# A change to a kernel

A Trainium2 kernel in raw Bass. Each change is traced through the code before it is run; then its result is given, and at the end why.

## The kernel

This version passes the check below. Parts that the changes do not touch are left out, as marked.

~~~python
from contextlib import ExitStack
import concourse.bass as bass
from concourse import mybir
F32 = mybir.dt.float32
F16 = mybir.dt.float16
I32 = mybir.dt.int32
U32 = mybir.dt.uint32
ALU = mybir.AluOpType
ACT = mybir.ActivationFunctionType
# ... lines 10 to 16 stand in the diff
GROUP = 4
class Lane:
    def __init__(self, sem):
        self.sem, self.value = sem, 0
    def add(self, by):
        self.value += by
        return (self, self.value)
class Queue:
    def __init__(self, lane):
        self.steps, self.lane, self.seen = [], lane, {}
    def put(self, issue, after=(), lane=None, by=1):
        waits = []
        for other, value in after:
            if self.seen.get(id(other), 0) < value:
                self.seen[id(other)] = value
                waits.append((other.sem, value))
        lane = lane or self.lane
        self.steps.append((waits, issue, lane.sem, by))
        return lane.add(by)
    def dma(self, lane, out, in_, after=()):
        return self.put(lambda e: e.dma_start(out, in_), after, lane, 16)
    def wait(self, event):
        self.steps.append(([(event[0].sem, event[1])], None, None, 0))
    def run(self, engine):
        for waits, issue, sem, by in self.steps:
            for other, value in waits:
                engine.wait_ge(other, value)
            if issue is not None:
                issue(engine).then_inc(sem, by)
def gnn_moe_kernel(nc, x, src, dst, w_root, w_neigh, b_gnn, rw1, rb1, rw2, rb2,
                   ew1, eb1, ew2, eb2, ew3, eb3, out):
    N, D = x.shape
    E = src.shape[0]
    NE, _, HID = ew1.shape
    RH = rw1.shape[1]
    KD = D // P
    KH = HID // P
    NB = -(-N // P)
    LAST = N - (NB - 1) * P
    FULL, TAIL = divmod(E, P)
    T = FULL + (TAIL > 0)
    NT = (E + NB * (P - 1)) // P
    TJ = -(-NT // P)
    W1 = D + 2
    W2 = 2 * D
    CODE = 256
    with ExitStack() as ctx:
        def sb(name, shape, dt=F32):
            return ctx.enter_context(nc.sbuf_tensor(name, shape, dt))
        def lane(name):
            return Lane(ctx.enter_context(nc.semaphore(name)))
        xn_table = nc.dram_tensor("xn_table", [NB * P, D], F32, kind="Internal").ap()
        h_table = nc.dram_tensor("h_table", [NB * P, D], F32, kind="Internal").ap()
        edge_list = nc.dram_tensor("edge_list", [P * NT, 1], F32, kind="Internal").ap()
        block_of = nc.dram_tensor("block_of", [1, P * TJ], I32, kind="Internal").ap()
        node = sb("node", [P, NB, D])
        big = sb("big", [P, NB * W2])
        rank = big[:, 0:NB * T // 2 + 1].bitcast(F16)[:, 0:NB * T].rearrange("p (b t) -> p b t", b=NB)
# ... lines 75 to 81 stand in the diff
        place = edges[:, 3 * T:4 * T]
        scratch = big[:, NB * T // 2 + 1:]
        bucket_i = scratch[:, 0:T].bitcast(I32)
# ... lines 85 to 93 stand in the diff
        ones = sb("ones", [P, P])
        idx = sb("idx", [P, NT], U32)
        local = sb("local", [P, NT])
        totals = sb("totals", [P, NB])
        base = sb("base", [P, NB])
        small = sb("small", [P, 8, NB])
        small_i = sb("small_i", [P, 2, NB], I32)
        seg = sb("seg", [P, TJ])
        seg_k = sb("seg_k", [P, TJ])
        seg_i = sb("seg_i", [P, TJ], I32)
        offs = sb("offs", [1, P * TJ], I32)
        stats = sb("stats", [P, NB, 6])
        mv = sb("mv", [P, NB, 2])
        rstd = sb("rstd", [P, NB])
        nsc = sb("nsc", [P, 3, NB])
        deg = sb("deg", [P, NB])
        rden = sb("rden", [P, NB])
        wg = sb("wg", [P, 2 * KD, D])
        bg = sb("bg", [1, D])
        tmp = sb("tmp", [P, 2, 2 * D])
        lhs = sb("lhs", [P, 2, 2 * KD * P])
        ps = [ctx.enter_context(nc.psum_tensor(f"ps{i}", [P, 512], F32)) for i in range(8)]
        pe, dve, act, pool, sp = (Queue(lane(f"s_{n}")) for n in ("pe", "dve", "act", "pool", "sp"))
        m_src = dve.put(lambda e: e.memset(src_i[:, FULL:T], NB * P))
        m_dst = dve.put(lambda e: e.memset(dst_i[:, FULL:T], 0))
        l_edges = lane("l_edges")
        for t, a in ((src_i, src), (dst_i, dst)):
            got_edges = sp.dma(l_edges, t[:, 0:FULL], a[0:P * FULL].rearrange("(p t) -> p t", p=P))
# ... lines 122 to 131 left out
        got_wg = sp.dma(l_w, bg[:, :], b_gnn.rearrange("(a n) -> a n", a=1))
        c_iota = pool.put(lambda e: e.iota(iota[:, :], [[1, P]], base=0, channel_multiplier=0,
# ... lines 134 to 139 left out
        c_id = pool.put(lambda e: e.affine_select(out=ident[:, :], in_=ident[:, :], compare_op=ALU.not_equal,
# ... lines 141 to 178 left out
        for b in range(NB):
            v_h = dve.put(lambda e, b=b: e.tensor_scalar(hot_h[b % 2], bucket_h, float(b), None, ALU.is_equal),
                          after=[v_scan[NB - 1]])
            if b == 0:
                v_place = dve.put(lambda e: e.scalar_tensor_tensor(place, rank[:, 0, :], base[:, 0:1], hot_h[0],
                                                                   ALU.add, ALU.mult), after=[v_h, v_base])
                continue
            v_t = dve.put(lambda e, b=b: e.scalar_tensor_tensor(term, rank[:, b, :], base[:, b:b + 1], hot_h[b % 2],
                                                                ALU.add, ALU.mult), after=[v_h, v_place])
            v_place = dve.put(lambda e: e.tensor_tensor(place, place, term, ALU.add), after=[v_t])
        place_i = bucket_i
        part_i = scratch[:, 2 * T:3 * T].bitcast(I32)
# ... lines 191 to 193 left out
        addr = edges[:, 0:T].bitcast(U32)
        v_addr = dve.put(lambda e: e.scalar_tensor_tensor(addr, part_i, float(NT), place_i, ALU.mult, ALU.add),
                         after=[v])
        assert TJ * NB <= 4 * D and 5 * T <= NB * (W2 - T // 2) - NB
        seen = tmp[:, :, :].rearrange("p a n -> p (a n)")[:, 0:TJ * NB].rearrange("p (j b) -> p j b", b=NB)
        v = dve.put(lambda e: e.tensor_tensor(seen, end_f.unsqueeze(1).to_broadcast([P, TJ, NB]),
                                              seg_k[:, :].unsqueeze(2).to_broadcast([P, TJ, NB]), ALU.is_le),
                    after=[v_end, c_segk])
        v = dve.put(lambda e: e.tensor_reduce(seg[:, :], seen, AX_X, ALU.add), after=[v])
        v = dve.put(lambda e: e.tensor_scalar(seg[:, :], seg[:, :], float(NB - 1), None, ALU.min), after=[v])
        v_seg = dve.put(lambda e: e.tensor_scalar(seg_i[:, :], seg[:, :], float(W2), None, ALU.mult), after=[v])
        l_seg = lane("l_seg")
        seg_out = sp.dma(l_seg, block_of.rearrange("a (p j) -> p (a j)", p=P), seg_i[:, :], after=[v_seg])
        got_offs = sp.dma(l_seg, offs[:, :], block_of, after=[seg_out])
        l_scatter = lane("l_scatter")
        for t in range(T):
            n = P if t < FULL else TAIL
# ... lines 211 to 237 stand in the diff
        ci = edges[:, NT:2 * NT].bitcast(I32)
        cl = edges[:, 2 * NT:3 * NT].bitcast(I32)
        v = dve.put(lambda e: e.tensor_copy(ci, coded), after=[listed, v_place])
# ... lines 241 to 249 stand in the diff
                    off = e.value_load(offs[0:1, k:k + 1], min_val=0, max_val=(NB - 1) * W2)
                    block = acc[:, bass.ds(off, width)]
                    return e.tensor_tensor(block, ps[k % BANKS][:, 0:width], block, ALU.add)
# ... lines 253 to 351 stand in the diff
        r1 = carve([KD, RH]).rearrange("p (k n) -> p k n", k=KD)
# ... lines 353 to 517 stand in the diff
        @block.sync
        def _(e):
            sp.run(e)
        @block.tensor
        def _(e):
            pe.run(e)
        @block.vector
        def _(e):
            dve.run(e)
        @block.scalar
        def _(e):
            act.run(e)
        @block.gpsimd
        def _(e):
# ... lines 532 to 535 left out
def kernel(**inputs):
# ... lines 537 to 541 left out
    for name in _INS:
        a = np.ascontiguousarray(inputs[name])
        arrays[f"in_{name}"] = a
        args.append(nc.dram_tensor(f"in_{name}", a.shape, mybir.dt.from_np(a.dtype), kind="ExternalInput").ap())
    args.append(nc.dram_tensor("result", arrays["in_x"].shape, F32, kind="ExternalOutput").ap())
    gnn_moe_kernel(nc, *args)
    done = run_bass_kernel_spmd(nc, [arrays], core_ids=[0])
    return done.results[0]["result"]
~~~

## The check

Each version is built for the chip and then run in the instruction-level simulator with its race detector on. The run must end, and the outputs must be finite and agree with the reference within bounds. A version can fail by a data race, a semaphore race, a deadlock, NaN or inf, wrong values, a read of memory that it has not written, or a refusal by the build. The simulator fills memory that was never written with NaN and refuses most reads of bytes that still belong to an earlier tile. The race detector takes semaphore waits and drains, with what follows from them, as order. Queue order serves between TensorE's matmuls and transposes, except in the row-tile case below; on another engine it does not order a compute instruction's write after an earlier compute instruction's read, whatever the distance. It also counts as data races, when nothing orders them, two engines on one PSUM bank and 32-partition quadrant, reads included; two matmuls from different row tiles of one tiling mode into one bank and quadrant; and two Pool instructions in which different Q7 cores both read or both write the same 16 partitions, the cores being counted from each operand's start partition. A wait on an engine's compute instruction covers its earlier compute instructions. Most reads of SBUF or PSUM bytes last written under another tensor's name are refused, padding included.

## Change 1, to the kernel above

~~~diff
--- before.py
+++ after.py
@@ -10,7 +10,8 @@
 AX_X = mybir.AxisListType.X
 P = 128
 EPS = 1e-5
-RING = 6
+SQUARES = 6
+HOTS = 6
 BANKS = 4
 LAG = 2
 TOP_PAD = 8
@@ -75,7 +76,9 @@
         acc = big[:, :]
         xnT = big[:, 0:NB * D].rearrange("p (b k m) -> p b k m", b=NB, k=KD)
         spare = big[:, NB * D:]
-        edges = sb("edges", [P, 4 * T])
+        SLOTS = 24
+        arena = sb("arena", [P, SLOTS * W1 + 2 * D])
+        edges = arena[:, 0:4 * T]
         src_i = edges[:, 0:T].bitcast(I32)
         dst_i = edges[:, T:2 * T].bitcast(I32)
         code = edges[:, 2 * T:3 * T]
@@ -85,9 +88,9 @@
         bucket_h = scratch[:, T:2 * T].bitcast(F16)[:, 0:T]
         hot_h = [scratch[:, (2 + i) * T:(3 + i) * T].bitcast(F16)[:, 0:T] for i in range(2)]
         term = scratch[:, 4 * T:5 * T]
-        work = sb("work", [P, RING * W2])
-        rows = work[:, :].rearrange("p (r w) -> p r w", r=RING)
-        hot = sb("hot", [P, RING, P])
+        rows1 = arena[:, 0:SLOTS * W1].rearrange("p (r w) -> p r w", w=W1)
+        rows2 = arena[:, 0:SLOTS * D].rearrange("p (r w) -> p r w", w=D)
+        hot = sb("hot", [P, HOTS, P])
         iota = sb("iota", [P, P])
         ident = sb("ident", [P, P])
         below = sb("below", [P, P])
@@ -211,27 +214,48 @@
             scattered = pool.put(lambda e, t=t, n=n: e.indirect_dma_start(
                 out=edge_list, out_offset=bass.IndirectOffsetOnAxis(ap=addr[0:n, t:t + 1], axis=0),
                 in_=code[0:n, t:t + 1], in_offset=None), after=[v_addr, list_zeroed], lane=l_scatter, by=16)
-        def layer_norm_scales(stat_events):
-            var, root, quot = nsc[:, 0, :], nsc[:, 1, :], nsc[:, 2, :]
-            v0 = dve.put(lambda e: e.tensor_scalar(var, mv[:, :, 1], EPS, None, ALU.add), after=stat_events)
+        def layer_norm_scales(stat_events, b0=0, n=NB):
+            var, root, quot = (nsc[:, i, b0:b0 + n] for i in range(3))
+            v0 = dve.put(lambda e: e.tensor_scalar(var, mv[:, b0:b0 + n, 1], EPS, None, ALU.add), after=stat_events)
             a0 = act.put(lambda e: e.activation(root, var, ACT.Sqrt), after=[v0])
             v1 = dve.put(lambda e: e.reciprocal(quot, root), after=[a0])
             v1 = dve.put(lambda e: e.tensor_tensor(quot, quot, var, ALU.mult), after=[v1])
             v1 = dve.put(lambda e: e.tensor_tensor(root, root, quot, ALU.add), after=[v1])
             v1 = dve.put(lambda e: e.tensor_scalar(root, root, 0.5, None, ALU.mult), after=[v1])
-            return dve.put(lambda e: e.reciprocal(rstd[:, :], root), after=[v1])
+            return dve.put(lambda e: e.reciprocal(rstd[:, b0:b0 + n], root), after=[v1])
         stat = [dve.put(lambda e, b=b: e.bn_stats(stats[:, b, :], node[:, b, :]), after=[got_x]) for b in range(NB)]
         v = [dve.put(lambda e, b=b: e.bn_aggr(mv[:, b, :], stats[:, b, :]), after=[stat[b]]) for b in range(NB)]
         v_rstd = layer_norm_scales(v)
         l_tab = lane("l_tab")
         CH = 7
+        xn_at = {}
+        def root_product(b):
+            for j in range(KD):
+                pe.put(lambda e, b=b, j=j: e.matmul(ps[6 + b % 2][:, 0:D], lhs[:, b % 2, j * P:(j + 1) * P],
+                                                    wg[:, j, :], start=(j == 0), stop=False),
+                       after=[moved[b], got_wg] + ([r_at[b - 2]] if b >= 2 else []))
+            prod[b] = pe.put(lambda e, b=b: e.matmul(ps[6 + b % 2][:, 0:D], ones[0:1, :], bg[:, :],
+                                                     start=False, stop=True))
+            r_at[b] = act.put(lambda e, b=b: e.activation(node[:, b, :], ps[6 + b % 2][:, 0:D], ACT.Copy),
+                              after=[prod[b], xn_written])
         for b in range(NB):
-            v_xn = dve.put(lambda e, b=b: e.tensor_scalar(node[:, b, :], node[:, b, :], mv[:, b, 0:1], rstd[:, b:b + 1],
+            xn_at[b] = v_xn = dve.put(lambda e, b=b: e.tensor_scalar(node[:, b, :], node[:, b, :], mv[:, b, 0:1], rstd[:, b:b + 1],
                                                           ALU.subtract, ALU.mult), after=[v_rstd])
             if b % CH == CH - 1 or b == NB - 1:
                 b0 = b - b % CH
                 xn_written = sp.dma(l_tab, xn_table[b0 * P:(b + 1) * P, :].rearrange("(b p) d -> p b d", p=P),
                                     node[:, b0:b + 1, :], after=[v_xn])
+        turned, moved, prod, r_at = {}, {}, {}, {}
+        for b in range(NB):
+            for j in range(KD):
+                turned[b] = pe.put(lambda e, b=b, j=j: e.transpose(ps[4 + b % 2][:, j * P:(j + 1) * P],
+                                                                   node[:, b, j * P:(j + 1) * P], ident[:, :]),
+                                   after=[xn_at[b], c_id] + ([moved[b - 2]] if b >= 2 else []))
+            moved[b] = act.put(lambda e, b=b: e.activation(lhs[:, b % 2, 0:D], ps[4 + b % 2][:, 0:D], ACT.Copy),
+                               after=[turned[b]] + ([prod[b - 2]] if b >= 2 else []))
+            if b:
+                root_product(b - 1)
+        root_product(NB - 1)
         l_list = lane("l_list")
         coded = edges[:, 0:NT]
         listed = sp.dma(l_list, coded, list_rows, after=[scattered])
@@ -241,9 +265,10 @@
         dve.put(lambda e: e.tensor_scalar(cl, ci, CODE - 1, None, ALU.bitwise_and), after=[v])
         v_idx = dve.put(lambda e: e.tensor_scalar(idx[:, :], ci.bitcast(U32), 8, None, ALU.logical_shift_right))
         v_local = dve.put(lambda e: e.tensor_scalar(local[:, :], cl, -1.0, None, ALU.add), after=[v_idx])
-        l_row = [lane(f"l_row{i}") for i in range(RING)]
+        l_row = [lane(f"l_row{i}") for i in range(SLOTS)]
         def edge_pass(table, table_written, width, first, square):
             ready = dve.put(lambda e: e.memset(acc, 0.0), after=first + [scattered])
+            ring = SLOTS - SQUARES if square else SLOTS
             hot_at, got, squared, summed, added = {}, {}, {}, {}, {}
             def add(k):
                 def issue(e):
@@ -253,99 +278,124 @@
                 added[k] = dve.put(issue, after=[summed[k], added.get(k - 1, ready), got_offs])
             for k in range(NT + LAG):
                 if k < NT:
-                    free = [summed[k - RING]] if k >= RING else list(first)
-                    got[k] = pool.put(lambda e, k=k: e.indirect_dma_start(
-                        out=rows[:, k % RING, 0:D], out_offset=None, in_=table,
+                    def free(depth):
+                        return [summed[k - depth]] if k >= depth else list(first)
+                    slot, sq = k % ring, ring + k % SQUARES
+                    row = rows2[:, slot, :] if square else rows1[:, slot, 0:D]
+                    got[k] = pool.put(lambda e, k=k, row=row: e.indirect_dma_start(
+                        out=row, out_offset=None, in_=table,
                         in_offset=bass.IndirectOffsetOnAxis(ap=idx[:, k:k + 1], axis=0)),
-                        after=[v_idx, table_written] + free, lane=l_row[k % RING], by=16)
+                        after=[v_idx, table_written] + free(ring), lane=l_row[slot], by=16)
                     hot_at[k] = dve.put(lambda e, k=k: e.tensor_scalar(
-                        hot[:, k % RING, :], iota[:, :], local[:, k:k + 1], None, ALU.is_equal),
-                        after=[v_local, c_iota] + free)
+                        hot[:, k % HOTS, :], iota[:, :], local[:, k:k + 1], None, ALU.is_equal),
+                        after=[v_local, c_iota] + free(HOTS))
                     need = [got[k], hot_at[k]]
+                    moving, total = rows1[:, slot, :], ps[k % BANKS][:, 0:width]
                     if square:
-                        squared[k] = act.put(lambda e, k=k: e.activation(
-                            rows[:, k % RING, D:W2], rows[:, k % RING, 0:D], ACT.Square),
-                            after=[got[k]] + free)
+                        squared[k] = act.put(lambda e, row=row, sq=sq: e.activation(rows2[:, sq, :], row, ACT.Square),
+                                             after=[got[k]] + free(SQUARES))
                         need.append(squared[k])
+                        moving = rows2[:, slot:sq + 1:sq - slot, :]
+                        total = total.rearrange("p (a w) -> p a w", a=2)
                     need += [added[k - BANKS]] if k >= BANKS else list(first)
-                    summed[k] = pe.put(lambda e, k=k: e.matmul(
-                        ps[k % BANKS][:, 0:width], hot[:, k % RING, :], rows[:, k % RING, 0:width],
-                        start=True, stop=True), after=need)
+                    summed[k] = pe.put(lambda e, k=k, moving=moving, total=total: e.matmul(
+                        total, hot[:, k % HOTS, :], moving, start=True, stop=True), after=need)
                 if k >= LAG:
                     add(k - LAG)
             return added[NT - 1]
-        v_one = dve.put(lambda e: e.memset(rows[:, :, D:W1], 1.0), after=[v_addr, v_local])
-        sums1 = edge_pass(xn_table, xn_written, W1, [v_one], False)
+        v_one = dve.put(lambda e: e.memset(rows1[:, :, D:W1], 1.0), after=[v_addr, v_local])
+        sums1 = edge_pass(xn_table, xn_written, W1, [v_one, r_at[NB - 1]], False)
         by_block = acc.rearrange("p (b w) -> p b w", w=W2)
         v_deg = dve.put(lambda e: e.tensor_copy(deg[:, :], by_block[:, :, D]), after=[sums1])
         v = dve.put(lambda e: e.tensor_scalar(rden[:, :], deg[:, :], 1.0, None, ALU.max), after=[v_deg])
         v_rden = dve.put(lambda e: e.reciprocal(rden[:, :], rden[:, :]), after=[v])
-        turned, moved, prod, h_at, h_written = {}, {}, {}, {}, None
-        for b in range(NB):
-            v_mean = dve.put(lambda e, b=b: e.tensor_scalar(tmp[:, b % 2, 0:D], by_block[:, b, 0:D], rden[:, b:b + 1],
-                                                            None, ALU.mult),
-                             after=[v_rden] + ([turned[b - 2]] if b >= 2 else []))
-            for j in range(2 * KD):
-                a = node[:, b, j * P:(j + 1) * P] if j < KD else tmp[:, b % 2, (j - KD) * P:(j - KD + 1) * P]
-                turned[b] = pe.put(lambda e, b=b, j=j, a=a: e.transpose(ps[4 + b % 2][:, j * P:(j + 1) * P], a,
-                                                                        ident[:, :]),
-                                   after=[v_mean, c_id] + ([moved[b - 2]] if b >= 2 else []))
-            moved[b] = act.put(lambda e, b=b: e.activation(lhs[:, b % 2, :], ps[4 + b % 2][:, :], ACT.Copy),
-                               after=[turned[b]] + ([prod[b - 2]] if b >= 2 else []))
-            for j in range(2 * KD):
-                pe.put(lambda e, b=b, j=j: e.matmul(ps[6 + b % 2][:, 0:D], lhs[:, b % 2, j * P:(j + 1) * P],
-                                                    wg[:, j, :], start=(j == 0), stop=False),
-                       after=[moved[b], got_wg] + ([h_at[b - 2]] if b >= 2 else []))
-            prod[b] = pe.put(lambda e, b=b: e.matmul(ps[6 + b % 2][:, 0:D], ones[0:1, :], bg[:, :],
-                                                     start=False, stop=True))
-            h_at[b] = dve.put(lambda e, b=b: e.tensor_scalar(node[:, b, :], ps[6 + b % 2][:, 0:D], 0.0, None, ALU.max),
-                              after=[prod[b]])
+        turned, moved, prod, h_at, v_mean, h_written = {}, {}, {}, {}, {}, None
+        HD = 3
+        mean = arena[:, 0:HD * D].rearrange("p (r d) -> p r d", d=D)
+        left = arena[:, HD * D:2 * HD * D].rearrange("p (r d) -> p r d", d=D)
+        pre = arena[:, 2 * HD * D:3 * HD * D].rearrange("p (r d) -> p r d", d=D)
+        def neighbour_product(b):
+            nonlocal h_written
+            for j in range(KD):
+                prod[b] = pe.put(lambda e, b=b, j=j: e.matmul(
+                    ps[HD + b % HD][:, 0:D], left[:, b % HD, j * P:(j + 1) * P], wg[:, KD + j, :],
+                    start=(j == 0), stop=(j == KD - 1)), after=[moved[b]] + ([h_at[b - HD]] if b >= HD else []))
+            v_pre = dve.put(lambda e, b=b: e.tensor_tensor(pre[:, b % HD, :], ps[HD + b % HD][:, 0:D],
+                                                           node[:, b, :], ALU.add),
+                            after=[prod[b], r_at[NB - 1]] + ([h_at[b - HD]] if b >= HD else []))
+            h_at[b] = act.put(lambda e, b=b: e.activation(node[:, b, :], pre[:, b % HD, :], ACT.Relu),
+                              after=[v_pre])
             if b % CH == CH - 1 or b == NB - 1:
                 b0 = b - b % CH
                 h_written = sp.dma(l_tab, h_table[b0 * P:(b + 1) * P, :].rearrange("(b p) d -> p b d", p=P),
                                    node[:, b0:b + 1, :], after=[h_at[b], xn_written])
-        sums2 = edge_pass(h_table, h_written, W2, [h_at[NB - 1], prod[NB - 1], turned[NB - 1]], True)
+        for b in range(NB + 1):
+            if b < NB:
+                v_mean[b] = dve.put(lambda e, b=b: e.tensor_scalar(
+                    mean[:, b % HD, :], by_block[:, b, 0:D], rden[:, b:b + 1], None, ALU.mult),
+                    after=[v_rden] + ([turned[b - HD]] if b >= HD else []))
+                for j in range(KD):
+                    turned[b] = pe.put(lambda e, b=b, j=j: e.transpose(
+                        ps[b % HD][:, j * P:(j + 1) * P], mean[:, b % HD, j * P:(j + 1) * P], ident[:, :]),
+                        after=[v_mean[b]] + ([moved[b - HD]] if b >= HD else [sums1]))
+                moved[b] = act.put(lambda e, b=b: e.activation(left[:, b % HD, :], ps[b % HD][:, 0:D], ACT.Copy),
+                                   after=[turned[b], sums1] + ([prod[b - HD]] if b >= HD else []))
+            if b:
+                neighbour_product(b - 1)
+        sums2 = edge_pass(h_table, h_written, W2, [h_at[NB - 1], prod[NB - 1]], True)
         sq = acc.rearrange("p (b w) -> p b w", w=W2)
+        XG = 7
         l_xr = [lane("l_xr0"), lane("l_xr1")]
-        XG = RING
-        xr = work[:, :].rearrange("p (h r d) -> p h r d", h=2, r=XG)
-        used = {}
-        x1_at, tanh_at = {}, {}
-        for b in range(NB):
-            g, r = divmod(b, XG)
-            if r == 0:
-                nb = min(XG, NB - b)
-                full = min(nb, NB - 1 - b)
-                wait_for = [sums2] + ([used[g - 2]] if g >= 2 else [])
+        xr = arena[:, 0:2 * XG * D].rearrange("p (h r d) -> p h r d", h=2, r=XG)
+        XD = 4
+        mid = arena[:, 2 * XG * D:2 * XG * D + 2 * XD * D].rearrange("p (r a d) -> p r a d", a=2, d=D)
+        used, x1_at, tanh_at, prod_at, got_xr, stat = {}, {}, {}, {}, {}, {}
+        def finish_x1(b):
+            g, i = divmod(b, XG)
+            hd, t1 = mid[:, b % XD, 0, :], mid[:, b % XD, 1, :]
+            v = dve.put(lambda e: e.tensor_tensor(t1, t1, sq[:, b, D:W2], ALU.add), after=[prod_at[b]])
+            tanh_at[b] = act.put(lambda e: e.activation(hd, t1, ACT.Tanh, scale=rden[:, b:b + 1]), after=[v])
+            if b:
+                add_x(b - 1)
+        def add_x(b):
+            g, i = divmod(b, XG)
+            used[g] = x1_at[b] = pool.put(lambda e: e.tensor_tensor(
+                node[:, b, :], mid[:, b % XD, 0, :], xr[:, g % 2, i, :], ALU.add),
+                after=[tanh_at[b], got_xr[g], prod_at[b]])
+            stat[b] = dve.put(lambda e: e.bn_stats(stats[:, b, :], node[:, b, :]), after=[x1_at[b]])
+        for g in range(-(-NB // XG)):
+            b, nb = g * XG, min(XG, NB - g * XG)
+            full = min(nb, NB - 1 - b)
+            def reload(g=g, b=b, nb=nb, full=full):
+                wait_for = [used[g - 2]] if g >= 2 else [sums2]
                 if full:
-                    got = sp.dma(l_xr[g % 2], xr[:, g % 2, 0:full, :],
-                                 x[b * P:(b + full) * P, :].rearrange("(b p) d -> p b d", p=P), after=wait_for)
+                    got_xr[g] = sp.dma(l_xr[g % 2], xr[:, g % 2, 0:full, :],
+                                       x[b * P:(b + full) * P, :].rearrange("(b p) d -> p b d", p=P), after=wait_for)
                 if full < nb:
-                    zr = dve.put(lambda e, g=g, full=full: e.memset(xr[:, g % 2, full, :], 0.0), after=wait_for)
-                    got = sp.dma(l_xr[g % 2], xr[0:LAST, g % 2, full, :], x[(NB - 1) * P:N, :], after=[zr])
-            hd, t1 = tmp[:, b % 2, 0:D], tmp[:, b % 2, D:2 * D]
-            a_hd = act.put(lambda e, b=b, hd=hd: e.activation(hd, node[:, b, :], ACT.Copy, scale=deg[:, b:b + 1]),
-                           after=[sums2, h_at[NB - 1]] + ([x1_at[b - 2]] if b >= 2 else []))
-            v = dve.put(lambda e, b=b, hd=hd, t1=t1: e.scalar_tensor_tensor(t1, sq[:, b, 0:D], -2.0, hd, ALU.mult, ALU.add),
-                        after=[a_hd])
-            v = dve.put(lambda e, b=b, t1=t1: e.tensor_tensor(t1, t1, node[:, b, :], ALU.mult), after=[v])
-            v = dve.put(lambda e, b=b, t1=t1: e.tensor_tensor(t1, t1, sq[:, b, D:W2], ALU.add), after=[v])
-            tanh_at[b] = act.put(lambda e, b=b, hd=hd, t1=t1: e.activation(hd, t1, ACT.Tanh, scale=rden[:, b:b + 1]),
-                                 after=[v])
-            x1_at[b] = dve.put(lambda e, b=b, g=g, r=r, hd=hd: e.tensor_tensor(node[:, b, :], hd, xr[:, g % 2, r, :],
-                                                                              ALU.add), after=[tanh_at[b], got])
-            used[g] = x1_at[b]
-            stat[b] = dve.put(lambda e, b=b: e.bn_stats(stats[:, b, :], node[:, b, :]), after=[x1_at[b]])
-        free = spare
+                    zr = pool.put(lambda e: e.memset(xr[:, g % 2, full, :], 0.0), after=wait_for)
+                    got_xr[g] = sp.dma(l_xr[g % 2], xr[0:LAST, g % 2, full, :], x[(NB - 1) * P:N, :], after=[zr])
+            reload()
+            for b in range(b, b + nb):
+                hd, t1 = mid[:, b % XD, 0, :], mid[:, b % XD, 1, :]
+                a_hd = act.put(lambda e, b=b, hd=hd: e.activation(hd, node[:, b, :], ACT.Copy, scale=deg[:, b:b + 1]),
+                               after=[sums2, h_at[NB - 1]] + ([x1_at[b - XD]] if b >= XD else []))
+                v = dve.put(lambda e, b=b, hd=hd, t1=t1: e.scalar_tensor_tensor(
+                    t1, sq[:, b, 0:D], -2.0, hd, ALU.mult, ALU.add),
+                    after=[a_hd] + ([tanh_at[b - XD]] if b >= XD else []))
+                p_ = pool.put(lambda e, b=b, t1=t1: e.tensor_tensor(t1, t1, node[:, b, :], ALU.mult), after=[v])
+                prod_at[b] = p_
+                if b >= 1:
+                    finish_x1(b - 1)
+        finish_x1(NB - 1)
+        add_x(NB - 1)
         at = 0
         def carve(shape):
             nonlocal at
             n = 1
-            for s in shape:
-                n *= s
-            got = free[:, at:at + n]
+            for d in shape:
+                n *= d
             at += n
-            return got
+            return big[:, at - n:at]
         e1 = carve([NE, KD, HID]).rearrange("p (e k n) -> p e k n", e=NE, k=KD)
         e2 = carve([NE, KH, HID]).rearrange("p (e k n) -> p e k n", e=NE, k=KH)
         e3 = carve([NE, KH, D]).rearrange("p (e k n) -> p e k n", e=NE, k=KH)
@@ -353,165 +403,205 @@
         r2 = carve([NE])
         NBR = 2 * NE * KH + 1
         bias_rows = carve([P])[0:NBR, :]
+        row_b2 = carve([NE])[0:1, :]
+        row_b3 = carve([D])[0:NE, :]
+        loaded = -(-at // W2)
         bias_cols = carve([NBR])
         b1 = bias_cols[:, 0:NE * KH].rearrange("p (e k) -> p e k", e=NE)
         b2 = bias_cols[:, NE * KH:2 * NE * KH].rearrange("p (e k) -> p e k", e=NE)
         br1 = bias_cols[:, 2 * NE * KH:NBR]
-        logits = carve([NB, TOP_PAD]).rearrange("p (b n) -> p b n", b=NB)
-        top = carve([NB, TOP_PAD]).rearrange("p (b n) -> p b n", b=NB)
-        top_i = carve([NB, TOP_PAD]).rearrange("p (b n) -> p b n", b=NB)
-        gate = carve([NB, TOP_PAD]).rearrange("p (b n) -> p b n", b=NB)
-        pick = carve([NB, TOP_PAD]).rearrange("p (b n) -> p b n", b=NB)
-        row_b2 = carve([NE])[0:1, :]
-        row_b3 = carve([D])[0:NE, :]
+        wide = [P, GROUP, TOP_PAD]
+        def carve_small():
+            return carve(wide[1:]).rearrange("p (b n) -> p b n", b=GROUP)
+        logits = carve_small()
+        top, top_i, pick = carve_small(), carve_small(), carve_small()
+        gates = [carve_small(), carve_small()]
+        scal = carve([8, GROUP]).rearrange("p (a b) -> p a b", a=8)
         gateT = carve([GROUP * P])
-        assert at <= NB * (W2 - D)
-        h1 = edges[:, 0:KH * GROUP * P].rearrange("p (k m) -> p k m", k=KH)
-        h2 = edges[:, KH * GROUP * P:2 * KH * GROUP * P].rearrange("p (k m) -> p k m", k=KH)
+        xnT = [carve([GROUP, KD, P]).rearrange("p (b k m) -> p b k m", b=GROUP, k=KD) for _ in range(2)]
+        rh = carve([GROUP * P])
+        h1 = carve([KH, GROUP * P]).rearrange("p (k m) -> p k m", k=KH)
+        h2 = carve([KH, GROUP * P]).rearrange("p (k m) -> p k m", k=KH)
+        xn = [carve([GROUP, D]).rearrange("p (b d) -> p b d", b=GROUP) for _ in range(2)]
+        assert at <= NB * W2
         done1 = x1_at[NB - 1]
         l_ew = lane("l_ew")
-        for k_out, a in ((e1, ew1), (e2, ew2), (e3, ew3)):
-            sp.dma(l_ew, k_out, a.rearrange("e (k p) n -> p e k n", p=P), after=[done1])
-        sp.dma(l_ew, r1, rw1.rearrange("(k p) n -> p k n", p=P))
+        clear = [x1_at[loaded]]
+        sp.dma(l_ew, r1, rw1.rearrange("(k p) n -> p k n", p=P), after=clear)
         sp.dma(l_ew, r2, rw2)
         sp.dma(l_ew, bias_rows[0:NE * KH, :], eb1.rearrange("e (k p) -> (e k) p", p=P))
         sp.dma(l_ew, bias_rows[NE * KH:2 * NE * KH, :], eb2.rearrange("e (k p) -> (e k) p", p=P))
         sp.dma(l_ew, bias_rows[2 * NE * KH:NBR, :], rb1.rearrange("(a n) -> a n", a=1))
         sp.dma(l_ew, row_b2, rb2.rearrange("(a n) -> a n", a=1))
-        got_ew = sp.dma(l_ew, row_b3, eb3)
+        sp.dma(l_ew, row_b3, eb3)
+        for k_out, a in ((e1, ew1), (e2, ew2), (e3, ew3)):
+            got_ew = sp.dma(l_ew, k_out, a.rearrange("e (k p) n -> p e k n", p=P))
         t_bias = pe.put(lambda e: e.transpose(ps[7][:, 0:NBR], bias_rows, ident[0:NBR, 0:NBR]),
-                        after=[got_ew, h_at[NB - 1]])
-        got_bias = act.put(lambda e: e.activation(bias_cols, ps[7][:, 0:NBR], ACT.Copy), after=[t_bias])
+                        after=[got_ew, sums2])
+        got_bias = act.put(lambda e: e.activation(bias_cols, ps[7][:, 0:NBR], ACT.Copy), after=[t_bias, done1])
         v_lpad = dve.put(lambda e: e.memset(logits, -1e30), after=[done1])
-        v = [dve.put(lambda e, b=b: e.bn_aggr(mv[:, b, :], stats[:, b, :]), after=[stat[b]]) for b in range(NB)]
-        v_rstd = layer_norm_scales(v)
-        turned2, moved2, rh_ps, rh_at, log_at, log_ps = {}, {}, {}, {}, {}, {}
         groups = [range(g, min(g + GROUP, NB)) for g in range(0, NB, GROUP)]
-        for g, blocks in enumerate(groups):
+        xn_at, turned, moved, rh_at, log_ps, gate_at, gate_read, pick_read, xnT_read, gts_read = ({} for _ in range(10))
+        def scales(g):
+            blocks = groups[g]
             b0, n = blocks[0], len(blocks)
             for b in blocks:
-                v_xn = dve.put(lambda e, b=b: e.tensor_scalar(tmp[:, b % 2, 0:D], node[:, b, :], mv[:, b, 0:1],
-                                                              rstd[:, b:b + 1], ALU.subtract, ALU.mult),
-                               after=[v_rstd, done1] + ([turned2[b - 2]] if b >= 2 else []))
+                v = dve.put(lambda e, b=b: e.bn_aggr(mv[:, b, :], stats[:, b, :]), after=[stat[b]])
+            v_rstd = layer_norm_scales([v], b0, n)
+            for i, b in enumerate(blocks):
+                xn_at[g] = dve.put(lambda e, i=i, b=b: e.tensor_scalar(
+                    xn[g % 2][:, i, :], node[:, b, :], mv[:, b, 0:1], rstd[:, b:b + 1], ALU.subtract, ALU.mult),
+                    after=[v_rstd, done1] + ([turned[g - 2]] if g >= 2 else []))
+        def turn(g):
+            n = len(groups[g])
+            for j in range(0, n, 2):
+                bank, m = ps[6 + j // 2], min(2, n - j)
+                clear = ([gate_at[g - 1]] if g else [got_bias]) if j == 0 else ([gts_read[g - 2]] if g >= 2 else [])
+                for i in range(m):
+                    for k in range(KD):
+                        at = (i * KD + k) * P
+                        turned[g] = pe.put(lambda e, i=i, j=j, k=k, at=at, bank=bank: e.transpose(
+                            bank[:, at:at + P], xn[g % 2][:, j + i, k * P:(k + 1) * P], ident[:, :]),
+                            after=[xn_at[g]] + clear)
+                moved[g] = act.put(lambda e, j=j, m=m, bank=bank: e.activation(
+                    xnT[g % 2][:, j:j + m, :, :].rearrange("p b k m -> p (b k m)"), bank[:, 0:m * D], ACT.Copy),
+                    after=[turned[g], done1] + ([xnT_read[g - 2]] if g >= 2 else []))
+        def route(g):
+            n = len(groups[g])
+            for k in range(KD):
+                t = pe.put(lambda e, k=k: e.matmul(ps[7][:, 0:n * P], r1[:, k, :], xnT[g % 2][:, 0:n, k, :],
+                                                   start=(k == 0), stop=(k == KD - 1)),
+                           after=[moved[g], got_bias] + ([gts_read[g - 2]] if g >= 2 else []))
+            rh_at[g] = act.put(lambda e: e.activation(rh[:, 0:n * P], ps[7][:, 0:n * P], ACT.Relu, bias=br1),
+                               after=[t, done1, got_bias] + ([log_ps[g - 1]] if g else []))
+        def choose(g):
+            n = len(groups[g])
+            for i in range(n):
+                pe.put(lambda e, i=i: e.matmul(ps[6][:, i * TOP_PAD:i * TOP_PAD + NE], rh[:, i * P:(i + 1) * P], r2,
+                                               start=True, stop=False), after=[rh_at[g], moved[g]])
+                log_ps[g] = pe.put(lambda e, i=i: e.matmul(ps[6][:, i * TOP_PAD:i * TOP_PAD + NE], ones[0:1, :],
+                                                           row_b2, start=False, stop=True))
+            v = dve.put(lambda e: e.tensor_copy(
+                logits[:, 0:n, 0:NE],
+                ps[6][:, 0:n * TOP_PAD].rearrange("p (i m) -> p i m", m=TOP_PAD)[:, :, 0:NE]),
+                after=[log_ps[g], v_lpad])
+            top_u = top_i.bitcast(U32)
+            for i in range(n):
+                v_t = dve.put(lambda e, i=i: e.max(top[:, i, :], logits[:, i, :]), after=[v])
+            for i in range(n):
+                v_t = dve.put(lambda e, i=i: e.max_index(top_u[:, i, :], top[:, i, :], logits[:, i, :]), after=[v_t])
+            shape = [P, n, TOP_PAD]
+            pk, gt = pick[:, 0:n, :], gates[g % 2][:, 0:n, :]
+            s_sum, s_p1, s_p2, s_w1, s_w2, s_d, s_i1, s_i2 = (scal[:, i, 0:n] for i in range(8))
+            v = dve.put(lambda e: e.tensor_tensor(pk, logits[:, 0:n, :], top[:, 0:n, 0:1].to_broadcast(shape),
+                                                  ALU.subtract), after=[v_t])
+            a = act.put(lambda e: e.activation(pk, pk, ACT.Exp), after=[v])
+            v = dve.put(lambda e: e.tensor_tensor(s_d, top[:, 0:n, 1], top[:, 0:n, 0], ALU.subtract))
+            a2 = act.put(lambda e: e.activation(s_p2, s_d, ACT.Exp), after=[v])
+            v = dve.put(lambda e: e.tensor_reduce(s_sum, pk[:, :, 0:NE], AX_X, ALU.add), after=[a])
+            v = dve.put(lambda e: e.reciprocal(s_p1, s_sum), after=[v])
+            v = dve.put(lambda e: e.tensor_tensor(s_p2, s_p2, s_p1, ALU.mult), after=[a2, v])
+            v = dve.put(lambda e: e.tensor_tensor(s_d, s_p2, s_p1, ALU.subtract), after=[v])
+            a = act.put(lambda e: e.activation(s_w2, s_d, ACT.Exp), after=[v])
+            dve.put(lambda e: e.tensor_copy(s_i1, top_u[:, 0:n, 0]))
+            v = dve.put(lambda e: e.tensor_copy(s_i2, top_u[:, 0:n, 1]))
+            numbers = iota[:, 0:TOP_PAD].unsqueeze(1).to_broadcast(shape)
+            dve.put(lambda e: e.tensor_tensor(gt, numbers, s_i1.unsqueeze(2).to_broadcast(shape), ALU.is_equal),
+                    after=[v] + ([gate_read[g - 2]] if g >= 2 else []))
+            v = dve.put(lambda e: e.tensor_tensor(pk, numbers, s_i2.unsqueeze(2).to_broadcast(shape), ALU.is_equal))
+            v1 = dve.put(lambda e: e.tensor_scalar(s_w1, s_w2, 1.0, None, ALU.add), after=[a])
+            v1 = dve.put(lambda e: e.reciprocal(s_w1, s_w1), after=[v1])
+            v1 = dve.put(lambda e: e.tensor_tensor(s_w2, s_w2, s_w1, ALU.mult), after=[v1])
+            dve.put(lambda e: e.tensor_tensor(gt, gt, s_w1.unsqueeze(2).to_broadcast(shape), ALU.mult))
+            v = dve.put(lambda e: e.tensor_tensor(pk, pk, s_w2.unsqueeze(2).to_broadcast(shape), ALU.mult), after=[v1])
+            gate_at[g] = dve.put(lambda e: e.tensor_tensor(gt, gt, pk, ALU.add), after=[v])
+        l_out = lane("l_out")
+        h1_at, h2_at, h1_read, y_at = {}, {}, {}, {}
+        YS = 2
+        n_y = 0
+        y_read = {}
+        def y_place(i):
+            return ps[4 + i % YS][:, 0:D]
+        def layer1(g, ex):
+            n = len(groups[g])
+            for m in range(KH):
                 for k in range(KD):
-                    turned2[b] = pe.put(lambda e, b=b, k=k: e.transpose(ps[b % 2][:, k * P:(k + 1) * P],
-                                                                       tmp[:, b % 2, k * P:(k + 1) * P], ident[:, :]),
-                                        after=[v_xn] + ([moved2[b - 2]] if b >= 2 else [sums2]))
-                moved2[b] = act.put(lambda e, b=b: e.activation(xnT[:, b, :, :].rearrange("p k m -> p (k m)"),
-                                                                ps[b % 2][:, 0:D], ACT.Copy),
-                                    after=[turned2[b], done1])
-            for k in range(KD):
-                rh_ps[g] = pe.put(lambda e, k=k, b0=b0, n=n, g=g: e.matmul(
-                    ps[2 + g % 2][:, 0:n * P], r1[:, k, :], xnT[:, b0:b0 + n, k, :],
-                    start=(k == 0), stop=(k == KD - 1)),
-                    after=[moved2[blocks[-1]], got_ew] + ([rh_at[g - 2]] if g >= 2 else [sums2]))
-            rh_at[g] = act.put(lambda e, g=g, n=n: e.activation(lhs[:, g % 2, 0:n * P], ps[2 + g % 2][:, 0:n * P],
-                                                                ACT.Relu, bias=br1),
-                               after=[rh_ps[g], prod[NB - 1], got_bias] + ([log_ps[g - 2]] if g >= 2 else []))
+                    t = pe.put(lambda e, m=m, k=k: e.matmul(
+                        ps[m][:, 0:n * P], e1[:, ex, k, m * P:(m + 1) * P], xnT[g % 2][:, 0:n, k, :],
+                        start=(k == 0), stop=(k == KD - 1)),
+                        after=[moved[g], got_bias] + ([h1_at[m]] if m in h1_at else []))
+                h1_at[m] = act.put(lambda e, m=m: e.activation(
+                    h1[:, m, 0:n * P], ps[m][:, 0:n * P], ACT.Relu, bias=b1[:, ex, m:m + 1]),
+                    after=[t, done1] + h1_read.get("all", []))
+            xnT_read[g] = t
+        def layer2(g, ex):
+            n = len(groups[g])
+            for m in range(KH):
+                for k in range(KH):
+                    t = pe.put(lambda e, m=m, k=k: e.matmul(
+                        ps[2 + m][:, 0:n * P], e2[:, ex, k, m * P:(m + 1) * P], h1[:, k, 0:n * P],
+                        start=(k == 0), stop=(k == KH - 1)),
+                        after=[h1_at[k]] + ([h2_at[m]] if m in h2_at else []))
+                h2_at[m] = act.put(lambda e, m=m: e.activation(
+                    h2[:, m, 0:n * P], ps[2 + m][:, 0:n * P], ACT.Relu, bias=b2[:, ex, m:m + 1]),
+                    after=[t, done1] + y_read.get("all", []))
+            h1_read["all"] = [t]
+        def layer3(g, ex):
+            nonlocal n_y
+            n = len(groups[g])
+            for i, b in enumerate(groups[g]):
+                for k in range(KH):
+                    t = pe.put(lambda e, i=i, k=k, at=y_place(n_y): e.matmul(
+                        at, h2[:, k, i * P:(i + 1) * P], e3[:, ex, k, :], start=(k == 0), stop=(k == KH - 1)),
+                        after=[h2_at[k]] + ([y_at[n_y - YS]] if n_y >= YS else []))
+                y_at[n_y] = dve.put(lambda e, i=i, b=b, at=y_place(n_y): e.scalar_tensor_tensor(
+                    node[:, b, :], at, gates[g % 2][:, i, ex:ex + 1], node[:, b, :], ALU.mult, ALU.add),
+                    after=[t, gate_at[g]] + ([y_at[n_y - n]] if n_y >= n else []))
+                n_y += 1
+            y_read["all"] = [t]
+        def last_bias(g):
+            nonlocal n_y
+            n = len(groups[g])
             for i in range(n):
-                pe.put(lambda e, g=g, i=i: e.matmul(ps[4 + g % 2][:, i * TOP_PAD:i * TOP_PAD + NE],
-                                                    lhs[:, g % 2, i * P:(i + 1) * P], r2, start=True, stop=False),
-                       after=[rh_at[g]] + ([log_at[g - 2]] if g >= 2 else [h_at[NB - 1], moved[NB - 1]]))
-                log_ps[g] = pe.put(lambda e, g=g, i=i: e.matmul(ps[4 + g % 2][:, i * TOP_PAD:i * TOP_PAD + NE],
-                                                                ones[0:1, :], row_b2, start=False, stop=True))
-            log_at[g] = dve.put(lambda e, g=g, b0=b0, n=n: e.tensor_copy(
-                logits[:, b0:b0 + n, 0:NE],
-                ps[4 + g % 2][:, 0:n * TOP_PAD].rearrange("p (i m) -> p i m", m=TOP_PAD)[:, :, 0:NE]),
-                after=[log_ps[g], v_lpad])
-        top_iu = top_i.bitcast(U32)
-        v_top = {}
-        for b in range(NB):
-            v_top[b] = dve.put(lambda e, b=b: e.max(top[:, b, :], logits[:, b, :]), after=[log_at[len(groups) - 1]])
-        for b in range(NB):
-            v_ti = dve.put(lambda e, b=b: e.max_index(top_iu[:, b, :], top[:, b, :], logits[:, b, :]), after=[v_top[b]])
-        maxi = top[:, :, 0:1].to_broadcast([P, NB, TOP_PAD])
-        v = dve.put(lambda e: e.tensor_tensor(pick, logits, maxi, ALU.subtract), after=[v_ti])
-        a_e = act.put(lambda e: e.activation(pick, pick, ACT.Exp), after=[v])
-        s_sum, s_p1, s_p2, s_w1, s_w2, s_d, s_i1, s_i2 = (small[:, i, :] for i in range(8))
-        v = dve.put(lambda e: e.tensor_reduce(s_sum, pick[:, :, 0:NE], AX_X, ALU.add), after=[a_e])
-        v_p1 = dve.put(lambda e: e.reciprocal(s_p1, s_sum), after=[v])
-        v = dve.put(lambda e: e.tensor_tensor(s_d, top[:, :, 1], top[:, :, 0], ALU.subtract))
-        a_e = act.put(lambda e: e.activation(s_p2, s_d, ACT.Exp), after=[v])
-        v = dve.put(lambda e: e.tensor_tensor(s_p2, s_p2, s_p1, ALU.mult), after=[a_e, v_p1])
-        v = dve.put(lambda e: e.tensor_tensor(s_d, s_p2, s_p1, ALU.subtract), after=[v])
-        a_e = act.put(lambda e: e.activation(s_w2, s_d, ACT.Exp), after=[v])
-        v = dve.put(lambda e: e.tensor_scalar(s_w1, s_w2, 1.0, None, ALU.add), after=[a_e])
-        v = dve.put(lambda e: e.reciprocal(s_w1, s_w1), after=[v])
-        v = dve.put(lambda e: e.tensor_tensor(s_w2, s_w2, s_w1, ALU.mult), after=[v])
-        dve.put(lambda e: e.tensor_copy(s_i1, top_iu[:, :, 0]))
-        v = dve.put(lambda e: e.tensor_copy(s_i2, top_iu[:, :, 1]))
-        wide = [P, NB, TOP_PAD]
-        numbers = iota[:, 0:TOP_PAD].unsqueeze(1).to_broadcast(wide)
-        dve.put(lambda e: e.tensor_tensor(gate, numbers, s_i1.unsqueeze(2).to_broadcast(wide), ALU.is_equal), after=[v])
-        v = dve.put(lambda e: e.tensor_tensor(pick, numbers, s_i2.unsqueeze(2).to_broadcast(wide), ALU.is_equal))
-        dve.put(lambda e: e.tensor_tensor(gate, gate, s_w1.unsqueeze(2).to_broadcast(wide), ALU.mult), after=[v])
-        v = dve.put(lambda e: e.tensor_tensor(pick, pick, s_w2.unsqueeze(2).to_broadcast(wide), ALU.mult))
-        v_gate = dve.put(lambda e: e.tensor_tensor(gate, gate, pick, ALU.add), after=[v])
-        l_out = lane("l_out")
-        h1_ps, h1_at, h2_ps, h2_at, y_ps, y_at = {}, {}, {}, {}, {}, {}
-        gt_at = {}
-        bias_read = None
-        router_read = [log_at[len(groups) - 1], rh_at[len(groups) - 1], moved2[NB - 1]]
-        n_y = 0
-        y_last = {}
-        for g, blocks in enumerate(groups):
+                t = pe.put(lambda e, i=i: e.transpose(ps[7][0:NE, i * P:(i + 1) * P], gates[g % 2][:, i, 0:NE],
+                                                      ident[:, :]),
+                           after=[gate_at[g], rh_at[min(g + 1, len(groups) - 1)]])
+            gts_read[g] = act.put(lambda e: e.activation(gateT[0:NE, 0:n * P], ps[7][0:NE, 0:n * P], ACT.Copy),
+                                  after=[t, done1] + y_read.get("bias", []))
+            gate_read[g] = t
+            for i, b in enumerate(groups[g]):
+                t = pe.put(lambda e, i=i, at=y_place(n_y): e.matmul(at, gateT[0:NE, i * P:(i + 1) * P], row_b3,
+                                                                    start=True, stop=True),
+                           after=[gts_read[g], y_at[n_y - YS]])
+                y_at[n_y] = dve.put(lambda e, b=b, at=y_place(n_y): e.tensor_tensor(
+                    node[:, b, :], at, node[:, b, :], ALU.add), after=[t, y_at[n_y - n]])
+                n_y += 1
+            y_read["bias"] = [t]
+        def store(g):
+            blocks = groups[g]
             b0, n = blocks[0], len(blocks)
-            for ex in range(NE):
-                s = (g, ex)
-                prev = (g, ex - 1) if ex else (g - 1, NE - 1)
-                for m in range(KH):
-                    for k in range(KD):
-                        h1_ps[s, m] = pe.put(lambda e, m=m, k=k, ex=ex, b0=b0, n=n: e.matmul(
-                            ps[m][:, 0:n * P], e1[:, ex, k, m * P:(m + 1) * P], xnT[:, b0:b0 + n, k, :],
-                            start=(k == 0), stop=(k == KD - 1)),
-                            after=[h1_at[prev, m]] if (prev, m) in h1_at else router_read)
-                    fr = [h2_ps[prev, KH - 1]] if (prev, KH - 1) in h2_ps else [v_local, scattered]
-                    h1_at[s, m] = act.put(lambda e, m=m, ex=ex, n=n: e.activation(
-                        h1[:, m, 0:n * P], ps[m][:, 0:n * P], ACT.Relu, bias=b1[:, ex, m:m + 1]),
-                        after=[h1_ps[s, m]] + fr)
-                for m in range(KH):
-                    for k in range(KH):
-                        h2_ps[s, m] = pe.put(lambda e, m=m, k=k, ex=ex, n=n: e.matmul(
-                            ps[2 + m][:, 0:n * P], e2[:, ex, k, m * P:(m + 1) * P], h1[:, k, 0:n * P],
-                            start=(k == 0), stop=(k == KH - 1)),
-                            after=[h1_at[s, k]] + ([h2_at[prev, m]] if (prev, m) in h2_at else router_read))
-                    fr = [y_last[prev]] if prev in y_last else [v_local, scattered]
-                    h2_at[s, m] = act.put(lambda e, m=m, ex=ex, n=n: e.activation(
-                        h2[:, m, 0:n * P], ps[2 + m][:, 0:n * P], ACT.Relu, bias=b2[:, ex, m:m + 1]),
-                        after=[h2_ps[s, m]] + fr)
-                for i, b in enumerate(blocks):
-                    bank = 4 + n_y % 3
-                    for k in range(KH):
-                        y = pe.put(lambda e, i=i, k=k, ex=ex, bank=bank: e.matmul(
-                            ps[bank][:, 0:D], h2[:, k, i * P:(i + 1) * P], e3[:, ex, k, :],
-                            start=(k == 0), stop=(k == KH - 1)),
-                            after=[h2_at[s, k]] + ([y_at[n_y - 3]] if n_y >= 3 else router_read))
-                    y_last[s] = y
-                    y_at[n_y] = dve.put(lambda e, b=b, ex=ex, bank=bank: e.scalar_tensor_tensor(
-                        node[:, b, :], ps[bank][:, 0:D], gate[:, b, ex:ex + 1], node[:, b, :], ALU.mult, ALU.add),
-                        after=[y, v_gate] + ([y_at[n_y - n]] if n_y >= n else []))
-                    n_y += 1
-            for i, b in enumerate(blocks):
-                t = pe.put(lambda e, i=i, b=b: e.transpose(ps[7][0:NE, i * P:(i + 1) * P], gate[:, b, 0:NE],
-                                                           ident[:, :]),
-                           after=[v_gate] + ([bias_read] if bias_read else []))
-            gt_at[g] = act.put(lambda e, n=n: e.activation(gateT[0:NE, 0:n * P], ps[7][0:NE, 0:n * P], ACT.Copy),
-                               after=[t])
-            for i, b in enumerate(blocks):
-                bank = 4 + n_y % 3
-                y = pe.put(lambda e, i=i, bank=bank: e.matmul(ps[bank][:, 0:D], gateT[0:NE, i * P:(i + 1) * P],
-                                                              row_b3, start=True, stop=True),
-                           after=[gt_at[g], y_at[n_y - 3]])
-                bias_read = y
-                y_at[n_y] = dve.put(lambda e, b=b, bank=bank: e.tensor_tensor(
-                    node[:, b, :], ps[bank][:, 0:D], node[:, b, :], ALU.add), after=[y, y_at[n_y - n]])
-                n_y += 1
             full = n if blocks[-1] < NB - 1 else n - 1
             if full:
-                stored = sp.dma(l_out, out[b0 * P:(b0 + full) * P, :].rearrange("(b p) d -> p b d", p=P),
-                                node[:, b0:b0 + full, :], after=[y_at[n_y - 1]])
+                done = sp.dma(l_out, out[b0 * P:(b0 + full) * P, :].rearrange("(b p) d -> p b d", p=P),
+                              node[:, b0:b0 + full, :], after=[y_at[n_y - 1]])
             if full < n:
-                stored = sp.dma(l_out, out[(NB - 1) * P:N, :], node[0:LAST, NB - 1, :], after=[y_at[n_y - 1]])
+                done = sp.dma(l_out, out[(NB - 1) * P:N, :], node[0:LAST, NB - 1, :], after=[y_at[n_y - 1]])
+            return done
+        for step in (scales, turn, route, choose):
+            step(0)
+        layer1(0, 0)
+        for g in range(len(groups)):
+            for ex in range(NE):
+                layer2(g, ex)
+                if ex + 1 < NE:
+                    layer1(g, ex + 1)
+                elif g + 1 < len(groups):
+                    layer1(g + 1, 0)
+                layer3(g, ex)
+                if g + 1 < len(groups) and ex < 4:
+                    (scales, turn, route, choose)[ex](g + 1)
+            last_bias(g)
+            stored = store(g)
         for done in (stored, h_written, seg_out, list_zeroed, scattered):
             sp.wait(done)
         block = ctx.enter_context(nc.Block())
~~~

### Trace

1. Hunks in order.
 - Constants: `RING` splits into `SQUARES = 6` and `HOTS = 6`.
 - `edges` and `work` merge into `arena` of `24*W1 + 2*D` columns; `rows1`, `rows2` and `hot` are views or tiles.
 - `layer_norm_scales` takes a block range. A new root phase uses `node`, `lhs`, `ps[4..7]`.
 - `edge_pass`: 24 or 18 row slots, 6 square slots, 24 `l_row` lanes, a stepped moving operand.
 - Neighbour phase: `mean`, `left`, `pre` in `arena`, banks 0 to 5.
 - Final edge combination: `xr`, `mid` in `arena`, two Pool `tensor_tensor` per block, a Pool memset.
 - Weights and work tiles are carved from all of `big`; router and experts are interleaved by group.

2. Shapes. Old `lhs` moved from one 512-column bank, so KD=2, D=256, W1=258, W2=512; `ps[2 + m]` below `ps[4]` gives KH=2. `arena` is 6192+512=6704 columns. Old `h1`/`h2` needed 2048 columns of `edges`, so 4T is at least 2048, and the assert with `T // 2` keeps T under 1024, so `edges` fits in 6704. Growth is at most 26816-12288-8192=6336 bytes; N is not printed, so no total can be formed.

3. Does `v_one` overwrite edge data still in use? It waits `v_local`, the last DVE reader of `cl`; that chain waits `listed`, which waits `scattered`, the last DMA to read `addr` and `code`. `first` carries `v_one` into the gathers. Closed.

4. Root phase. Transposes of block b write `ps[4 + b % 2]` after `xn_at[b]` and `moved[b - 2]`. Could an earlier PSUM reader in the left-out lines be live? `xn_at[0]` follows every earlier DVE put, and via `a0` every earlier ScalarE put, so both engines' reads are covered. b=0: `moved[0]`, no product. b=1: `moved[1]`, then product 0 into bank 6. b=2: `moved[2]` waits `prod[0]`, which exists. Product 2 waits `r_at[0]`. `r_at` overwrites `node` after `xn_written`, already its final value when called, and after the PE transposes through `prod[b]`. The memset of `ones` is left out. Closed on the printed lines.

5. Accumulation there: `start=(j == 0)`, then j=1, then the bias row, all in one group per bank. The Trainium skill's PSUM page says the first matmul clears the bits and later ones add; no second group opens in that bank before `r_at`. The values are root plus bias, and `wg[:, KD + j, :]` supplies the neighbour half.

6. Pass 1. k=0: slot 0, hot 0, bank 0, after `first`, which contains `r_at[NB - 1]`. k=6: hot 0 waits `summed[0]`. k=24: slot 0 waits `summed[0]`, whose matmul waited `got[0]`, so lane 0 never has two gathers in flight. The ones in columns 256 and 257 survive since gathers write `0:D`. In the last trip, `add(NT - 1)` comes at k=NT+1. `acc` memset waits `first` and `scattered`.

7. Pass 2. ring=18. k=0: slot 0, sq 18, slice `0:19:18` names 0 and 18. k=17: slot 17, sq 23, slice `17:24:6` names 17 and 23. k=18: slot 0, sq 18 again. As 18 is a multiple of 6, the step is 18, 12 or 6, never zero, and always two rows. Width is 2*256=512, one bank. Gather 18 waits `summed[0]`; square 6 waits `summed[0]`. Rows2 ends at 6144. Old square and hot readers from the phases before are covered by `prod[NB - 1]` and `h_at[NB - 1]`.

8. Neighbour phase. b<3: transposes wait `sums1`, so the DVE adds have left banks 0 to 3. b=3: `mean` slot 0 waits `turned[0]`, `left` waits `prod[0]`, bank 0 waits `moved[0]`. Product 3 in bank 3 waits `h_at[0]`, which followed the DVE read. `pre` slot waits `h_at[b - HD]`. `h_at` writes `node` after `v_pre` read it. In pass 2 the `acc` memset waits `h_at[NB - 1]`, past every `v_mean`.

9. Edge combination. `xr` takes 3584 columns, `mid` 2048, ending at 5632. Pool operands are all SBUF, as the GPSIMD page requires, and each runs on the same 128 partitions. b=4 reuses slot 0: `a_hd` waits `x1_at[0]`, the stt waits `tanh_at[0]`. At iteration 4, `add_x` has reached block 1, so the key exists. `tanh` overwrites `hd` after the DVE chain that read it. `reload` for g=2 waits `used[0]`: at block 14 the last `add_x` was block 11, so `used[0]` is block 6, final. The zeroed pad slot: memset by Pool, then `zr` before the DMA, then `got_xr` before the Pool add. Closed. `node` is overwritten after `prod_at[b]` and `tanh_at[b]`.

10. Early weight load. `clear = [x1_at[loaded]]` and the writes span blocks 0 to `loaded`-1 of `big`. All reads of those `sq` blocks precede that Pool event through `tanh_at`. Everything carved after `loaded` is written after `done1` (`got_bias`, `v_lpad`, `moved`, `xn_at`, `h1_at`), or after an event that waited on it. SP has queued all reloads earlier, so no cycle.

11. Capacity of `big`. The fixed part outside weights is about 8 K columns; weights are NE*1536. The old assert demanded roughly NE*1536+1180 within 216*NB. NE=4 gives NB at least 34, while the new total near 14200 needs NB at least 28; NE=6 gives 48 against about 34. The old assert implies the new one. `ex < 4` needs NE of at least 4 for `choose(g + 1)` to be built; NE is not printed.

12. Banks 6 and 7. `turn(0)`: bank 6 waits `got_bias`, bank 7 follows on PE. `route(0)` writes bank 7 after the last `moved`. `choose(0)` writes bank 6 after `rh_at[0]` and `moved[0]`. `turn(1)`: bank 6 waits `gate_at[0]`, past the DVE copy; bank 7 has an empty `clear`, but PE already waited `rh_at[0]`, its last reader. `last_bias(0)` writes bank 7 after `rh_at[1]`. `turn(2)` waits `gts_read[0]`. In the last group, PE had already waited the previous `gts_read` for its bias matmuls. Closed.

13. `choose` scratch tiles. Is `logits` of group g written over a DVE read of g-1? The copy waits `log_ps[g]`, whose PE stream waited `gate_at[g - 1]` in `turn(g)`. That covers `top`, `top_i`, `scal`, `pick`. Inside: `gt` multiply has no `after`, but the preceding `s_w2` multiply waited the reciprocal, which is later than both `is_equal` writes. `s_d` is rewritten after `a2`. `gates[g % 2]` waits `gate_read[g - 2]`.

14. Experts. Order: layer2(0,0), layer1(0,1), layer3(0,0). `h1` rewrite waits the last layer2 matmul via `h1_read`; `h2` rewrite waits layer3 via `y_read`. Bank m waits `h1_at[m]`, bank 2+m waits `h2_at[m]`, banks 4/5 wait `y_at[n_y - 2]`, and defaults freeze `at`. The DVE update of `node` waits `y_at[n_y - n]`, the same block one expert earlier. `xnT` parity reuse waits `xnT_read[g - 2]`, final since all layer1 calls of g-2 precede `turn(g)`. `layer1(g + 1, 0)` comes at ex=NE-1, after `turn` at ex=1. No circular wait appears; `last_bias` waits `rh_at[g + 1]`, issued earlier.

15. Forecast: no fault is found. The riskiest new access is the weight DMA into `big` while later blocks still read `sq`, closed by `clear = [x1_at[loaded]]`. What remains is the unseen sizes (SBUF total, NE) and left-out setup lines. A pass is expected.

Verdict before the run: it passes the check (chance of passing: 84 in 100).

### Result

The version passed the check.

## Why change 1 passed

A near version failed with a data race:

~~~text
PsumBankConflict: PSUM bank conflict (core 0): Activation READ(ps6) and the earlier PE WRITE(ps6) both use PSUM bank 6, partitions 0-31, and nothing orders them: the earlier instruction is PE instruction #2204 and engine Activation is only synchronized with PE instructions through #2202.
Prior Instruction I-6957 :  PE Matmult out=[dt.float32@ps6_set+384:[[512, 128], [1, 128]]] in=[dt.float32@ident_set:[[128, 128], [1, 128]], dt.float32@big_set+15621:[[25088, 128], [1, 128]]] start_tensor_calc=True stop_tensor_calc=True is_transpose=True tile_size=(128, 128) tile_position=(0, 0)  update:S[s_pe]++1
[cut]
~~~

From that version to this one (the hunks that bear on the fault; 3 others are left out):

~~~diff
--- before.py
+++ after.py
@@ -454,12 +454,16 @@
                     after=[v_rstd, done1] + ([turned[g - 2]] if g >= 2 else []))
         def turn(g):
-            for i in range(len(groups[g])):
-                half = ps[6][:, (i % 2) * D:(i % 2 + 1) * D]
-                for k in range(KD):
-                    turned[g] = pe.put(lambda e, i=i, k=k, half=half: e.transpose(
-                        half[:, k * P:(k + 1) * P], xn[g % 2][:, i, k * P:(k + 1) * P], ident[:, :]),
-                        after=[xn_at[g]] + ([moved[g, i - 2]] if i >= 2 else [gate_at[g - 1]] if g else [got_bias]))
-                moved[g, i] = act.put(lambda e, i=i, half=half: e.activation(
-                    xnT[g % 2][:, i, :, :].rearrange("p k m -> p (k m)"), half, ACT.Copy),
+            n = len(groups[g])
+            for j in range(0, n, 2):
+                bank, m = ps[6 + j // 2], min(2, n - j)
+                clear = ([gate_at[g - 1]] if g else [got_bias]) if j == 0 else ([gts_read[g - 2]] if g >= 2 else [])
+                for i in range(m):
+                    for k in range(KD):
+                        at = (i * KD + k) * P
+                        turned[g] = pe.put(lambda e, i=i, j=j, k=k, at=at, bank=bank: e.transpose(
+                            bank[:, at:at + P], xn[g % 2][:, j + i, k * P:(k + 1) * P], ident[:, :]),
+                            after=[xn_at[g]] + clear)
+                moved[g] = act.put(lambda e, j=j, m=m, bank=bank: e.activation(
+                    xnT[g % 2][:, j:j + m, :, :].rearrange("p b k m -> p (b k m)"), bank[:, 0:m * D], ACT.Copy),
                     after=[turned[g], done1] + ([xnT_read[g - 2]] if g >= 2 else []))
         def route(g):
@@ -514,9 +518,9 @@
         l_out = lane("l_out")
         h1_at, h2_at, h1_read, y_at = {}, {}, {}, {}
-        YS = 4
+        YS = 2
         n_y = 0
         y_read = {}
         def y_place(i):
-            return ps[4 + i % YS // 2][:, (i % 2) * D:(i % 2 + 1) * D]
+            return ps[4 + i % YS][:, 0:D]
         def layer1(g, ex):
             n = len(groups[g])
~~~

The easiest place to break was PSUM sharing in `turn`, where PE fills a bank that ScalarE drains. The check counts two engines on one PSUM bank and 32-partition quadrant as a race. The Trainium skill's PSUM page says the same of the chip, disjoint columns included.

The near version gave each block half of `ps[6]`, and block 1's transposes had no wait on block 0's copy (`moved[g, i - 2]` only `if i >= 2`). The message fits: the PE write is at `ps6_set+384`, the second half with k=1, and ScalarE is synchronized only through #2202. The reader is likely block 0's copy.

In this version two blocks share a bank, but one copy reads it after the last transpose: `after=[turned[g], done1]`. The next pair goes to `ps[6 + j // 2]`, bank 7. Reuse is held by `gate_at[g - 1]` for bank 6. For bank 7 it is held by PE's earlier wait on `rh_at[g - 1]` in `choose` and, from group 2, by `gts_read[g - 2]`.

`YS = 2` with `ps[4 + i % YS][:, 0:D]` removes the same pattern between PE and the VectorE update. The near version's `YS = 4` let a write to one half run beside a read of the other; that pair was not run to a message.

The trace in hindsight. The forecast was right. Step 12 decided it, with step 14 for banks 4 and 5. Step 12 closed the bank reuse but never asked whether a copy could overlap later transposes into its own bank, and the final step ranked the weight DMA as riskiest instead.

Step 11 is false in "NE=6 gives 48". The old need is 9216 + 1189 = 10405 columns, and 216 × 48 = 10368, so NB must be 49.

The message's `big` row of 25088 gives NB = 49, and its offset 15621 matches the carve order at NE = 6 with RH = 128. The new total is then 17285 of 25088 columns, and `ex < 4` is satisfied. The pass settles the SBUF total. Step 4 rested on left-out setup lines.

To carry over. When a change packs several tiles into one PSUM bank, check that every read of the bank by another engine waits for the last write into any of its columns, and that the next write waits for that read.
